# A change to a kernel

A Trainium2 kernel in Tile for eight cores. Each change is traced through the code before it is run; then its result is given, and at the end why.

## The inputs

From the reference program:

~~~python
kernel_name = 'mk_cond_seq_d2_seqx_r4_c2bbf0'
~~~

The reference program's inputs, by name, type and shape, before any split over the cores:

~~~text
x: bfloat16 [4, 512, 256]
cond_256: bfloat16 [4, 64]
L0_cond_Wd: bfloat16 [128, 256]
L0_cond_bd: bfloat16 [128]
L0_cond_Wu: bfloat16 [256, 128]
L0_cond_bu: bfloat16 [256]
L0_cond_Wdd: bfloat16 [32768, 64]
L0_cond_bdd: bfloat16 [32768]
L0_cond_Wdu: bfloat16 [32768, 64]
L0_cond_bdu: bfloat16 [32768]
L1_cond_attn_gamma_w: bfloat16 [256, 64]
L1_cond_attn_beta_w: bfloat16 [256, 64]
L1_cond_W_q: bfloat16 [256, 256]
L1_cond_W_k: bfloat16 [256, 256]
L1_cond_W_v: bfloat16 [256, 256]
L1_cond_W_o: bfloat16 [256, 256]
L1_cond_attn_alpha_w: bfloat16 [256, 64]
L1_cond_ffn_gamma_w: bfloat16 [256, 64]
L1_cond_ffn_beta_w: bfloat16 [256, 64]
L1_cond_gate_w: bfloat16 [1024, 256]
L1_cond_hidden_w: bfloat16 [1024, 256]
L1_cond_out_w: bfloat16 [256, 1024]
L1_cond_out_b: bfloat16 [256]
L1_cond_ffn_alpha_w: bfloat16 [256, 64]
~~~

## The kernel

This version passes the check below. Parts that the changes do not touch are left out, as marked.

~~~python
from contextlib import ExitStack
import concourse.bass as bass
from concourse import mybir
AF = mybir.ActivationFunctionType
ALU = mybir.AluOpType
AX = mybir.AxisListType
F32 = mybir.dt.float32
FR = mybir.dt.float32r
BF = mybir.dt.bfloat16
ALL8 = ("core_a", "core_b", "hbm")
P = 128
def input_shard_spec():
# ... lines 13 to 18 left out
        "L0_cond_Wd": (ALL8, None),
        "L0_cond_Wu": (ALL8, None),
    }
def kernel(tc, ins, outs):
    nc = tc.nc
    with ExitStack() as ctx:
        ctx.enter_context(nc.allow_low_precision(reason="bf16 operands, fp32 accumulation"))
        ctx.enter_context(nc.allow_non_contiguous_dma(reason="small strided loads"))
        sb = ctx.enter_context(tc.sbuf_pool(name="sb", bufs=1))
        ps = ctx.enter_context(tc.psum_pool(name="ps", bufs=1))
        def S2(shape, dt, name):
            return ps.tile(shape, dt, name=name, tag="st", bufs=2)
        def B1(shape, dt, name):
            return ps.tile(shape, dt, name=name, tag="x", bufs=3)
        oa = ps.tile([P, 512], F32, name="oa")
        rcvd = sb.tile([P, 8, 32], BF, name="rcvd")
        rcvu = sb.tile([P, 8, 32], BF, name="rcvu")
        ev = [sb.tile([P, 8, 256], BF, name=f"ev{t}") for t in range(2)]
        ctx.enter_context(tc.manual_schedule())
        V, A, T, G, SP = nc.vector, nc.scalar, nc.tensor, nc.gpsimd, nc.sync
        mm = T.matmul
        nc.scalar.preload_act_table_set("natural_log_exp_and_others")
        wdd = [sb.tile([P, 16, 64], BF, name=f"wdd{c}") for c in range(2)]
        wdu = [sb.tile([P, 16, 64], BF, name=f"wdu{c}") for c in range(2)]
        sdd = ins["L0_cond_Wdd"].rearrange("(p j) h -> p j h", j=32)
        sdu = ins["L0_cond_Wdu"].rearrange("(p j) h -> p j h", j=32)
        for c in range(2):
            SP.dma_start(out=wdd[c][:], in_=sdd[:, 16 * c:16 * c + 16, :])
        cond = ins["cond_256"]
        hb = sb.tile([8, P], BF, name="hb")
        V.memset(hb[:], 0.0)
        warm = sb.tile([P, P], BF, name="warm")
        V.memset(warm[:], 1.0)
        ident = sb.tile([P, P], BF, name="ident")
        V.memset(ident[:], 1.0)
        G.affine_select(ident[:], ident[:], pattern=[[-1, P]], compare_op=ALU.is_equal, fill=0.0, base=0, channel_multiplier=1)
        wd = sb.tile([16, 256], BF, name="wd")
        bdd = sb.tile([16, 256], BF, name="bdd")
        wu = sb.tile([32, P], BF, name="wu")
        bdu = sb.tile([32, P], BF, name="bdu")
        A.dma_start(out=wd[:], in_=ins["L0_cond_Wd"][:, :])
        A.dma_start(out=bdd[:], in_=ins["L0_cond_bdd"].rearrange("(n d) -> n d", d=256))
        for c in range(2):
            SP.dma_start(out=wdu[c][:], in_=sdu[:, 16 * c:16 * c + 16, :])
        G.dma_start(out=hb[0:4, 0:64], in_=cond[:, :])
        G.dma_start(out=hb[4:8, 64:128], in_=cond[:, :])
        G.dma_start(out=wu[:], in_=ins["L0_cond_Wu"][:, :])
        G.dma_start(out=bdu[:], in_=ins["L0_cond_bdu"].rearrange("(d n) -> d n", n=P))
        pid = SP.partition_id()
        half = pid % 2
        bat = pid // 2
        xs = [sb.tile([P, 2, 256], BF, name=f"xs{i}") for i in range(2)]
        x = ins["x"]
        SP.dma_start(out=xs[0][:], in_=x[0, bass.ds(half * 256, 256), :].rearrange("(t p) d -> p t d", p=P))
        SP.dma_start(out=xs[1][:], in_=x[0, bass.ds(256 - half * 256, 256), :].rearrange("(t p) d -> p t d", p=P))
        tb = sb.tile([P, 64], BF, name="tb")
        SP.dma_start(out=tb[:], in_=cond[bass.ds(bat, 1), :].rearrange("a h -> (a h)").partition_broadcast(P))
        bd = sb.tile([P, 2], BF, name="bd")
        for dup in range(2):
            A.dma_start(out=bd[64 * dup:64 * dup + 64, :], in_=ins["L0_cond_bd"].rearrange("(n two) -> n two", two=2))
        bur = sb.tile([1, 256], BF, name="bur")
        A.dma_start(out=bur[:], in_=ins["L0_cond_bu"].rearrange("(a d) -> a d", a=1))
        adw = sb.tile([P, 6, 2, 64], BF, name="adw")
        for i, nm in enumerate(["attn_gamma_w", "attn_beta_w", "attn_alpha_w", "ffn_gamma_w", "ffn_beta_w", "ffn_alpha_w"]):
            SP.dma_start(out=adw[:, i, :, :], in_=ins["L1_cond_" + nm].rearrange("(q two) h -> q two h", two=2))
        ob = sb.tile([P, 2], BF, name="ob")
        SP.dma_start(out=ob[:], in_=ins["L1_cond_out_b"].rearrange("(q two) -> q two", two=2))
        wn = {}
        for nm in ["W_q", "W_k", "W_v"]:
            t = sb.tile([P, 2, 256], BF, name="n" + nm)
            SP.dma_start(out=t[:], in_=ins["L1_cond_" + nm].rearrange("(oh op) d -> op oh d", op=P))
            wn[nm] = t
        wo = sb.tile([P, 2, 256], BF, name="wo")
        SP.dma_start(out=wo[:], in_=ins["L1_cond_W_o"].rearrange("(q two) d -> q two d", two=2))
        gw = sb.tile([P, 8, 256], BF, name="gw")
        hw = sb.tile([P, 8, 256], BF, name="hw")
        ow = sb.tile([P, 2, 1024], BF, name="ow")
        id10 = sb.tile([32, 32], BF, name="id10")
        identf = sb.tile([P, P], FR, name="identf")
        onerow = sb.tile([1, 512], BF, name="onerow")
# ... lines 99 to 104 stand in the diff
        wkT = sb.tile([P, 2, 16, 32], FR, name="wkT")
        vaug = sb.tile([P, 4, 16, 17], BF, name="vaug")
        blk4 = sb.tile([P, 4], BF, name="blk4")
        blk = sb.tile([P, 4, 32], BF, name="blk")
        V.memset(zer[:], 0.0)
        V.memset(blk4[:], 1.0)
        G.affine_select(blk4[:], blk4[:], pattern=[[-32, 4]], compare_op=ALU.is_ge, fill=0.0, base=0, channel_multiplier=1)
        G.affine_select(blk4[:], blk4[:], pattern=[[32, 4]], compare_op=ALU.is_ge, fill=0.0, base=15, channel_multiplier=-1)
        V.tensor_scalar_mul(id10[:], ident[0:32, 0:32], 10.0)
        V.memset(onerow[:], 1.0)
        V.memset(eps[:], 1e-6)
        V.memset(blk[:], 0.0)
        V.memset(vaug[:, :, :, 16:17], 1.0)
# ... lines 118 to 123 stand in the diff
        def fill(n):
            for _ in range(n):
                mm(oa[:, 440:512], lhsT=warm[:], rhs=warm[:, 0:72], start=True, stop=True, skip_group_check=True)
        fill(30)
        hT = sb.tile([P, 8], BF, name="hT")
        hypd = oa[:, 0:128].rearrange("p (n r b) -> p n r b", n=16, r=2)
        wT = [sb.tile([P, P, 16], BF, name=f"wT{k}") for k in range(2)]
        def hyp_tp(k, c):
            src = (wdd, wdu)[k][c]
            for hh, cp, al in ((0, V.tensor_copy, S2), (1, A.copy, B1)):
                tp = al([P, 4, P], BF, f"tp{k}{c}{hh}")
                for i in range(4):
                    T.transpose(tp[:, i, :], src[:, 8 * hh + 2 * i:8 * hh + 2 * i + 2, :].rearrange("p a h -> p (a h)"), ident[:])
                cp(wT[k][:, :, 8 * c + 4 * hh:8 * c + 4 * hh + 4], tp[:].rearrange("p i q -> p q i"))
        def bc4(ap, k, n):
            return ap.unsqueeze(2).to_broadcast([k, n, 4])
        hyp_tp(0, 0)
        hyp_tp(0, 1)
        hps = B1([P, 8], BF, "hps")
        T.transpose(hps[:], hb[:], ident[0:8, 0:8])
        V.tensor_copy(hT[:], hps[:])
        for r in range(2):
            mm(hypd[:, :, r, :], lhsT=wd[:, r::2], rhs=bc4(id10[0:16, 0:16], 16, 16), start=(r == 0), stop=False)
            mm(hypd[:, :, r, :], lhsT=bdd[:, r::2], rhs=bc4(ident[0:16, 0:16], 16, 16), start=False, stop=False)
        hyp_tp(1, 0)
        for n in range(16):
            mm(hypd[:, n, :, :], lhsT=wT[0][:, 8 * n:8 * n + 8, :].rearrange("p a b -> p (a b)"), rhs=hT[:], start=False, stop=(n == 15))
        sndd = sb.tile([P, 4, 2, 32], BF, name="sndd")
        sndu = sb.tile([P, 4, 2, 32], BF, name="sndu")
        V.tensor_scalar_mul(
            sndd[:], hypd.rearrange("p n r b -> p b (n r)").unsqueeze(2).to_broadcast([P, 4, 2, 32]), 0.1)
        cc = ctx.enter_context(tc.collective(
            replica_groups=[list(range(8))], shared_outs=[rcvd[:], rcvu[:], ev[0][:], ev[1][:]], sems=4))
        cs = cc.sems
        inc = cc.remote_dma_broadcast_einops(rcvd[:], sndd[:].rearrange("p b e f -> p (b e) f"), remote_sem=cs[0], rearrange="R p S f -> S p R f")
        cc.wait_inc(cs[0], inc, acquire=[rcvd[:]])
        hyp_tp(1, 1)
        hypu_t = B1([P, 512], F32, "hypu")
        hypu = hypu_t[:, 0:128].rearrange("p (d n b) -> p d n b", d=16, n=2)
        for dl2 in range(2):
            for par in range(2):
                o = hypu[64 * dl2:64 * dl2 + 64, :, par, :]
                mm(o, lhsT=wu[:, par::2], rhs=bc4(id10[:, dl2::2], 32, 16), start=(par == 0), stop=False, skip_group_check=True)
                mm(o, lhsT=bdu[:, par::2], rhs=bc4(ident[0:32, dl2:32:2], 32, 16), start=False, stop=False, skip_group_check=True)
        xT = [sb.tile([P, 2, 256], BF, name=f"xT{i}") for i in range(2)]
        for i in range(2):
            xp = B1([P, 2, 256], BF, f"xp{i}")
            for t in range(2):
                for r in range(2):
                    T.transpose(xp[:, r, P * t:P * t + P], xs[i][:, t, r::2], ident[:])
            (V.tensor_copy, A.copy)[i](xT[i][:], xp[:])
        for dl in range(16):
            mm(hypu[:, dl, :, :], lhsT=wT[1][:, 8 * dl:8 * dl + 8, :].rearrange("p a b -> p (a b)"), rhs=hT[:], start=False, stop=True, skip_group_check=True)
        V.tensor_scalar_mul(
            sndu[:], hypu.rearrange("p d n b -> p b (d n)").unsqueeze(2).to_broadcast([P, 4, 2, 32]), 0.1)
        inc = cc.remote_dma_broadcast_einops(rcvu[:], sndu[:].rearrange("p b e f -> p (b e) f"), remote_sem=cs[1], rearrange="R p S f -> S p R f")
        cc.wait_inc(cs[1], inc, acquire=[rcvu[:]])
        G.dma_start(out=gw[:], in_=ins["L1_cond_gate_w"].rearrange("(c p) d -> p c d", p=P))
        G.dma_start(out=hw[:], in_=ins["L1_cond_hidden_w"].rearrange("(c p) d -> p c d", p=P))
# ... lines 183 to 189 stand in the diff
                    for dup in range(2):
                        mm(dn[par][64 * dup:64 * dup + 64, 256 * i:256 * i + 256], lhsT=rd[:, 2 * par + r::4], rhs=xT[i][:, r, :],
                           start=(r == 0 and i == 0), stop=True, skip_group_check=True)
# ... lines 193 to 229 stand in the diff
            for r in range(2):
                mm(up[:, r, :], lhsT=ru[64 * r:64 * r + 64, par::2], rhs=dnT[par][64 * r:64 * r + 64, :], start=False, stop=True, skip_group_check=True)
        for r in range(2):
            A.activation(sq[r][:], up[:, r, :], AF.Square)
        def w_tp(nm, src, cp, dst, view):
            tp = B1([P, 2, 2, P], BF, "t" + nm)
            for a in range(2):
                for b in range(2):
                    T.transpose(tp[:, a, b, :], src(a, b), ident[:])
            cp(dst, view(tp))
        wvT = sb.tile([P, 2, 256], FR, name="wvT")
        woT = sb.tile([P, 2, 2, P], BF, name="woT")
        heads = lambda tp: tp[:].rearrange("p r o (h e) -> p r (o h) e", e=16)
        w_tp("q", lambda r, oh: wn["W_q"][:, oh, r::2], A.copy, wqT[:, :, :, 0:16], heads)
# ... lines 244 to 359 stand in the diff
        h2 = [sb.tile([P, 2, P], BF, name=f"h2{t}") for t in range(2)]
        aT = [sb.tile([P, 8, P], BF, name=f"aT{t}") for t in range(2)]
# ... lines 362 to 367 stand in the diff
                x2.extend(B1([P, 512], F32, f"x2p{t}") for t in range(2))
            for t in range(2):
                ts = slice(P * t, P * t + P)
                for r in range(2):
                    mm(x2[t][:, P * r:P * r + P], lhsT=identf[:], rhs=x1T[:, r, ts], start=(r == 0), stop=True, skip_group_check=True)
                for r in range(2):
                    mm(x2[t][:, P * r:P * r + P], lhsT=woT[:, 0, r, :], rhs=oT[0][:, ts], start=False, stop=True, skip_group_check=True)
        def proj_b():
            for t in range(2):
                ts = slice(P * t, P * t + P)
# ... lines 378 to 419 stand in the diff
                V.scalar_tensor_tensor(h2a[:, t, r, :], x2v[:, r, :], ada[:, GF, r:r + 1], rs2[:, t], op0=ALU.mult, op1=ALU.mult)
            for r in range(2):
                V.tensor_scalar_add(h2[t][:, r, :], h2a[:, t, r, :], ada[:, BF_, r:r + 1])
        def post5(x2, t):
            x2v = x2[:, 0:256].rearrange("p (r q) -> p r q", r=2)
# ... lines 425 to 431 stand in the diff
        bad = sb.tile([P, 1], BF, name="bad")
        badi = sb.tile([1, 1], mybir.dt.int32, name="badi")
        V.tensor_reduce(mn[:], ssum[:].rearrange("p g t j -> p (g t j)"), axis=AX.X, op=ALU.min)
        V.tensor_scalar(bad[:], mn[:], 1e-30, None, op0=ALU.is_lt)
        badp = oa[0:1, 400:401]
        mm(badp, lhsT=bad[:], rhs=ones[:, 0:1], start=True, stop=True)
        V.tensor_copy(badi[:], badp)
        fill(8)
        for t in range(2):
            post2(x2[t], t)
            fill(4)
        flag = nc.values_load(badi[0:1, 0:1])
        with tc.If(flag > 0):
            kst = sb.tile([P, 512], FR, name="kst")
            qst = sb.tile([P, 256], FR, name="qst")
            qAs = sb.tile([P, 256], FR, name="qAs")
            vst = sb.tile([P, 4, 4, 17], BF, name="vst")
            mexp = sb.tile([P, 2, P], BF, name="mexp")
            ons = sb.tile([P, 2, 4, 16], BF, name="ons")
            V.memset(mexp[:], 0.0)
            with tc.For_i(0, 4, 1) as gi:
                V.tensor_copy(kst[:], kT[:, bass.ds(gi, 1), :].rearrange("p a k -> p (a k)").bitcast(F32))
                V.tensor_copy(qst[:], qT[:, bass.ds(gi, 1), :].rearrange("p a k -> p (a k)").bitcast(F32))
                V.tensor_copy(vst[:], vaug[:, :, bass.ds(gi * 4, 4), :])
                for j in range(4):
                    pr = slice(32 * j, 32 * j + 32)
                    s_ = S2([P, 2, 512], F32, f"s{j}")
                    for t in range(2):
                        mm(s_[:, t, :], lhsT=qst[pr, P * t:P * t + P], rhs=kst[pr, :], start=True, stop=True)
                    V.tensor_reduce(mexp[:, :, 32 * j + 16:32 * j + 17], s_[:], axis=AX.X, op=ALU.max, negate=True)
                qq = oa[:, 0:256]
                mm(qq, lhsT=identf[:], rhs=qst[:], start=True, stop=True)
                for t in range(2):
                    mm(qq[:, P * t:P * t + P], lhsT=mexp[:, t, :], rhs=ident[:], start=False, stop=True, skip_group_check=True)
                A.copy(qAs[:], qq)
                for j in range(4):
                    pr = slice(32 * j, 32 * j + 32)
                    st = S2([P, 4, 256], F32, f"sf{j}")
                    for kt in range(4):
                        mm(st[:, kt, :], lhsT=kst[pr, P * kt:P * kt + P], rhs=qAs[pr, :], start=True, stop=True)
                    pt = sb.tile([P, 4, 256], BF, name=f"pf{j}", tag="pf", bufs=1)
                    A.activation(pt[:], st[:], AF.Exp, scale=0.25)
                    for t in range(2):
                        for kt in range(4):
                            mm(og[:, t, j, :], lhsT=pt[:, kt, P * t:P * t + P], rhs=vst[:, kt, j, :], start=(kt == 0), stop=(kt == 3))
                V.reciprocal(rc[:, 0], og[:, :, :, 16])
                V.tensor_tensor(ons[:], og[:, :, :, 0:16], rc[:, 0].unsqueeze(3).to_broadcast([P, 2, 4, 16]), op=ALU.mult)
                V.tensor_copy(on[:, :, bass.ds(gi * 64, 64)], ons[:].rearrange("p t j e -> p t (j e)"))
            for ih in range(2):
# ... lines 481 to 494 stand in the diff
                for c in range(4):
                    for r in range(2):
                        mm(gh[:, k, c, :], lhsT=w[r][:, 4 * c4 + c, :], rhs=h2[t][:, r, :], start=(r == 0), stop=(r == 1))
            c_ = slice(4 * c4, 4 * c4 + 4)
            A.activation(sg[t][:, c_, :], gh[:, 0], AF.Silu)
            V.tensor_tensor(aT[t][:, c_, :], gh[:, 1], sg[t][:, c_, :], op=ALU.mult)
        fin = [oa[:, 256 * t:256 * t + 256] for t in range(2)]
        cpy = []
        def down(t, c4):
            op = fin[t]
            if c4 == 0:
                for r in range(2):
                    mm(op[:, r::2], lhsT=x2b[:, t, r, :], rhs=identf[:], start=(r == 0), stop=False, skip_group_check=True)
            for c in range(4):
                mm(op.rearrange("p (q r) -> p r q", r=2), lhsT=aT[t][:, 4 * c4 + c, :], rhs=owT[c4][:, c, :, :], start=False, stop=(c4 == 1 and c == 3), skip_group_check=True)
            if c4 == 1:
                cpy.append(A.copy(mine[t][:], op))
                inc = cc.remote_dma_broadcast_einops(ev[t][:], mine[t][:], remote_sem=cs[2 + t], repeat="R p f -> S p R f")
                cc.wait_inc(cs[2 + t], inc, acquire=[ev[t][:]])
        fill(24)
        gate_hid(0, 0)
        gate_hid(0, 1)
        down(0, 0)
        gate_hid(1, 0)
        down(0, 1)
        gate_hid(1, 1)
        down(1, 0)
        down(1, 1)
        st0 = SP.dma_start(out=out[0], in_=ev[0][:])
        tc.add_manual_dep(st0.ins, cpy[1].ins.name, mybir.DependencyInfo(mybir.DependencyClass.Sync, mybir.DependencyReason.DATA), reason="second gather first")
        SP.dma_start(out=out[1], in_=ev[1][:])
~~~

## The check

Each version is built for the chip and then run in the instruction-level simulator with its race detector on. The run must end, and the outputs must be finite and agree with the reference within bounds. A version can fail by a data race, a semaphore race, a deadlock, NaN or inf, wrong values, a read of memory that it has not written, or a refusal by the build. The simulator fills memory that was never written with NaN and refuses most reads of bytes that still belong to an earlier tile. Tile gives a tile its slot at its first write; tiles of one tag take their slots in the order in which the code first writes them, while other ready work may be reordered; a deadlock over slots is found when the kernel is built.

## Change 1, to the kernel above

~~~diff
--- before.py
+++ after.py
@@ -99,6 +99,8 @@
         ones = warm
         eps = sb.tile([P, 1], F32, name="eps")
         onecol = sb.tile([P, 1], F32, name="onecol")
+        win = sb.tile([P, 1], F32, name="win")
+        mean_w = sb.tile([P, P], BF, name="mean_w")
         negm = sb.tile([P, 1], F32, name="negm")
         zer = sb.tile([P, 2, 16, 16], F32, name="zer")
         wqT = sb.tile([P, 2, 16, 32], FR, name="wqT")
@@ -118,6 +120,8 @@
         V.tensor_copy(identf[:], ident[:])
         V.reduce_sum(onecol[:], ident[:].rearrange("p (j i) -> p j i", i=32)[:, :, 16], axis=AX.X)
         V.tensor_scalar_mul(negm[:], onecol[:], -1.005)
+        V.tensor_scalar_mul(win[:], onecol[:], 300.0)
+        V.memset(mean_w[:], 1.0 / 256)
         V.tensor_copy(blk[:, :, 16], blk4[:])
         V.tensor_copy(wqT[:, :, :, 16:32], zer[:])
         A.copy(wkT[:, :, :, 16:32], zer[:])
@@ -183,7 +187,10 @@
         G.dma_start(out=ow[:], in_=ins["L1_cond_out_w"].rearrange("(q two) d -> q two d", two=2))
         rd = rcvd[:].rearrange("p c f -> p (c f)")
         dn = [B1([P, 512], F32, f"dn{par}") for par in range(2)]
-        fill(6)
+        up = S2([P, 2, 512], F32, "up")
+        for r in range(2):
+            for i in range(2):
+                mm(up[:, r, 256 * i:256 * i + 256], lhsT=ident[:], rhs=xT[i][:, r, :], start=(i == 0), stop=True, skip_group_check=True)
         for r in range(2):
             for i in range(2):
                 for par in range(2):
@@ -193,37 +200,20 @@
         dnT = [sb.tile([P, 512], BF, name=f"dnT{par}") for par in range(2)]
         V.tensor_scalar(dnT[0][:], dn[0][:], bd[:, 0:1], 0.0, op0=ALU.add, op1=ALU.max)
         A.activation(dnT[1][:], dn[1][:], AF.Relu, bias=bd[:, 1:2])
-        up = S2([P, 2, 512], F32, "up")
-        for r in range(2):
-            mm(up[:, r, :], lhsT=bur[:, r::2], rhs=onerow[:], start=True, stop=True)
-            for t in range(4):
-                mm(up[:, r, P * t:P * t + P], lhsT=xs[t // 2][:, t % 2, r::2], rhs=ident[:], start=False, stop=True, skip_group_check=True)
+        for r in range(2):
+            mm(up[:, r, :], lhsT=bur[:, r::2], rhs=onerow[:], start=False, stop=True, skip_group_check=True)
         adm = sb.tile([P, 6, 2, 64], BF, name="adm")
         V.tensor_tensor(adm[:], adw[:], tb[:].unsqueeze(1).unsqueeze(1).to_broadcast([P, 6, 2, 64]), op=ALU.mult)
         ada = sb.tile([P, 6, 2], F32, name="ada")
-        beta = sb.tile([P, 2, 2], FR, name="beta")
         fob = sb.tile([P, 2], F32, name="fob")
         GA, BA, AA, GF, BF_, AF_ = range(6)
         V.reduce_sum(ada[:], adm[:], axis=AX.X)
-        V.tensor_copy(beta[:], ada[:, BA, :].unsqueeze(2).to_broadcast([P, 2, 2]))
         V.tensor_tensor(fob[:], ob[:], ada[:, AF_, :], op=ALU.mult)
         for r in range(2):
             V.tensor_scalar_mul(wo[:, r, :], wo[:, r, :], ada[:, AA, r:r + 1])
         gwT = [sb.tile([P, 8, P], BF, name=f"gwT{r}") for r in range(2)]
         hwT = [sb.tile([P, 8, P], BF, name=f"hwT{r}") for r in range(2)]
         owT = [sb.tile([P, 4, 2, P], BF, name=f"owT{i}") for i in range(2)]
-        def ffn_tp(k, i, cp):
-            tp = B1([P, 8, P], BF, f"tpf{k}{i}")
-            if k < 2:
-                src, dst = ((gw, gwT), (hw, hwT))[k]
-                for c in range(8):
-                    T.transpose(tp[:, c, :], src[:, c, i::2], ident[:])
-                cp(dst[i][:], tp[:])
-            else:
-                for c in range(4):
-                    for r in range(2):
-                        T.transpose(tp[:, 2 * c + r, :], ow[:, r, P * (4 * i + c):P * (4 * i + c) + P], ident[:])
-                cp(owT[i][:], tp[:].rearrange("p (c r) q -> p c r q", r=2))
         ru = rcvu[:].rearrange("p c f -> p (c f)")
         sq = [sb.tile([P, 512], BF, name=f"sq{r}") for r in range(2)]
         for par in range(2):
@@ -244,116 +234,28 @@
         w_tp("k", lambda r, oh: wn["W_k"][:, oh, r::2], V.tensor_copy, wkT[:, :, :, 0:16], heads)
         ms = B1([P, 512], F32, "ms")
         for r in range(2):
-            mm(ms[:], lhsT=ones[:], rhs=sq[r][:], start=(r == 0), stop=(r == 1))
-        lg = sb.tile([P, 512], F32, name="lg")
+            mm(ms[:], lhsT=mean_w[:], rhs=sq[r][:], start=(r == 0), stop=(r == 1))
         rs = sb.tile([P, 512], F32, name="rs")
-        A.activation(lg[:], ms[:], AF.Ln, bias=eps[:], scale=1.0 / 256)
-        A.activation(rs[:], lg[:], AF.Exp, scale=-0.5)
-        w_tp("v", lambda r, oh: wn["W_v"][:, oh, r::2], V.tensor_copy, wvT[:], lambda tp: tp[:].rearrange("p r o c -> p r (o c)"))
-        ffn_tp(0, 0, V.tensor_copy)
-        ffn_tp(0, 1, A.copy)
-        w_tp("o", lambda ih, r: wo[:, r, P * ih:P * ih + P], A.copy, woT[:], lambda tp: tp[:])
         x1T = sb.tile([P, 2, 256], FR, name="x1T")
-        h1 = sb.tile([P, 2, 512], FR, name="h1")
+        h1 = sb.tile([P, 2, 512], F32, name="h1")
+        h1b = sb.tile([P, 2, 512], FR, name="h1b")
+        h1c = sb.tile([P, 2, 512], FR, name="h1c")
         hs = sb.tile([P, 2], F32, name="hs")
-        for r in range(2):
-            V.scalar_tensor_tensor(h1[:, r, :], up[:, r, :], ada[:, GA, r:r + 1], rs[:], op0=ALU.mult, op1=ALU.mult, accum_out=hs[:, r:r + 1])
-        hm = sb.tile([P, 2, 2], FR, name="hm")
-        V.tensor_scalar_mul(hm[:], hs[:].unsqueeze(2).to_broadcast([P, 2, 2]), -1.0 / 512)
+        hm = sb.tile([P, 2], F32, name="hm")
         kT = sb.tile([P, 4, 512], FR, name="kT")
         qT = sb.tile([P, 4, 256], FR, name="qT")
         qA = [sb.tile([P, 256], FR, name=f"qA{g}") for g in range(4)]
-        kbias = sb.tile([P, 4], F32, name="kbias")
         ksq = [sb.tile([P, 512], BF, name=f"ksq{g}") for g in range(4)]
         qsq = [sb.tile([P, 256], BF, name=f"qsq{g}") for g in range(4)]
         R2 = sb.tile([P, 4], F32, name="R2")
         lnq = [sb.tile([P, 256], F32, name=f"lnq{g}") for g in range(4)]
-        kmb = oa[:, 412:420].rearrange("p (k two) -> p k two", two=2)
-        bb = oa[:, 400:412].rearrange("p (k two) -> p k two", two=2)
-        qvb = sb.tile([P, 6], F32, name="qvb")
-        def beta_terms():
-            for g in range(4):
-                for r in range(2):
-                    mm(bb[:, g, :], lhsT=wqT[:, r, 4 * g:4 * g + 4, :].rearrange("p a b -> p (a b)"), rhs=beta[:, r, :], start=(r == 0), stop=(r == 1))
-            for ih in range(2):
-                for r in range(2):
-                    mm(bb[:, 4 + ih, :], lhsT=wvT[:, r, P * ih:P * ih + P], rhs=beta[:, r, :], start=(r == 0), stop=(r == 1))
-            V.scalar_tensor_tensor(qvb[:, 0:4], onecol[:].to_broadcast([P, 4]), 260.0, bb[:, 0:4, 0], op0=ALU.mult, op1=ALU.add)
-            V.tensor_copy(qvb[:, 4:6], bb[:, 4:6, 0])
-        def prep_a(g, first=False):
-            kp = B1([P, 512], F32, f"kp{g}")
-            wk = [wkT[:, r, 4 * g:4 * g + 4, :].rearrange("p a b -> p (a b)") for r in range(2)]
-            for r in range(2):
-                mm(kp[:], lhsT=wk[r], rhs=h1[:, r, :], start=(r == 0), stop=(r == 1))
-            for r in range(2):
-                mm(kmb[:, g, :], lhsT=wk[r], rhs=hm[:, r, :], start=(r == 0), stop=(r == 1))
-            V.tensor_scalar_add(kbias[:, g:g + 1], kmb[:, g, 0:1], onecol[:])
-            V.tensor_scalar_add(kT[:, g, :], kp[:], kbias[:, g:g + 1])
-            qp = B1([P, 256], F32, f"qp{g}")
-            for r in range(2):
-                mm(qp[:], lhsT=wqT[:, r, 4 * g:4 * g + 4, :].rearrange("p a b -> p (a b)"), rhs=h1[:, r, 0:256], start=(r == 0), stop=(r == 1))
-            if first:
-                beta_terms()
-            V.tensor_scalar_add(qT[:, g, :], qp[:], qvb[:, g:g + 1])
-            if first:
-                A.activation(ksq[g][:], kT[:, g, :].bitcast(F32), AF.Square)
-                A.activation(qsq[g][:], qT[:, g, :].bitcast(F32), AF.Square)
-            else:
-                G.tensor_tensor(ksq[g][:], kT[:, g, :].bitcast(F32), kT[:, g, :].bitcast(F32), op=ALU.mult)
-                G.tensor_tensor(qsq[g][:], qT[:, g, :].bitcast(F32), qT[:, g, :].bitcast(F32), op=ALU.mult)
-        def prep_b(g):
-            kb = B1([P, 512], F32, f"kb{g}")
-            mm(kb[:], lhsT=blk[:].rearrange("p j i -> p (j i)"), rhs=ksq[g][:], start=True, stop=True)
-            V.reduce_max(R2[:, g:g + 1], kb[:], axis=AX.X)
-            qb = B1([P, 256], F32, f"qb{g}")
-            mm(qb[:], lhsT=blk[:].rearrange("p j i -> p (j i)"), rhs=qsq[g][:], start=True, stop=True)
-            A.activation(lnq[g][:], qb[:], AF.Ln, bias=eps[:], scale=R2[:, g:g + 1])
-            A.activation(lnq[g][:], lnq[g][:], AF.Exp, scale=0.5)
-            V.scalar_tensor_tensor(qA[g][:], lnq[g][:], negm[:], qT[:, g, :].bitcast(F32), op0=ALU.mult, op1=ALU.add)
-        def vproj(t2, cp):
-            vp = B1([P, 2, 256], F32, f"vp{t2}")
-            for t in range(2):
-                for r in range(2):
-                    tt = 2 * t2 + t
-                    mm(vp[:, t, :], lhsT=h1[:, r, P * tt:P * tt + P], rhs=wvT[:, r, :], start=(r == 0), stop=(r == 1))
-            cp(vaug[:, 2 * t2:2 * t2 + 2, :, 0:16], vp[:].rearrange("p t (h e) -> p t h e", e=16))
         on = sb.tile([P, 2, 256], BF, name="on")
         ssum = sb.tile([P, 4, 2, 4], F32, name="ssum")
         rc = sb.tile([P, 4, 2, 4], F32, name="rc")
         og = oa[:, 256:392].rearrange("p (t j e) -> p t j e", t=2, j=4)
+        oT = [sb.tile([P, 256], BF, name=f"oT{ih}") for ih in range(2)]
         pts = {}
-        def st_exp(p, c):
-            st = S2([P, 2, 2, 256], F32, f"st{p}{c}")
-            g = p // 2
-            for k2 in range(2):
-                for hh in range(2):
-                    j = 2 * (p % 2) + hh
-                    pr = slice(32 * j, 32 * j + 32)
-                    kt = 2 * c + k2
-                    mm(st[:, hh, k2, :], lhsT=kT[pr, g, P * kt:P * kt + P], rhs=qA[g][pr, :], start=True, stop=True)
-            pt = sb.tile([P, 2, 2, 256], BF, name=f"pt{p}{c}", tag="pt", bufs=5)
-            A.activation(pt[:], st[:], AF.Exp, scale=0.25)
-            pts[p, c] = pt
-        def pv(p):
-            for hh in range(2):
-                h = 2 * p + hh
-                for t in range(2):
-                    for kt in range(4):
-                        mm(og[:, t, h % 4, :], lhsT=pts[p, kt // 2][:, hh, kt % 2, P * t:P * t + P], rhs=vaug[:, kt, h, :], start=(kt == 0), stop=(kt == 3))
-        def norm(g):
-            V.tensor_scalar_max(ssum[:, g], og[:, :, :, 16], 1e-36)
-            V.reciprocal(rc[:, g], ssum[:, g])
-            V.tensor_tensor(
-                on[:, :, 64 * g:64 * g + 64].rearrange("p t (j e) -> p t j e", e=16),
-                og[:, :, :, 0:16], rc[:, g].unsqueeze(3).to_broadcast([P, 2, 4, 16]), op=ALU.mult)
-        oT = [sb.tile([P, 256], BF, name=f"oT{ih}") for ih in range(2)]
-        def o_tp(ih):
-            otp = B1([P, 256], BF, f"otp{ih}")
-            for t in range(2):
-                T.transpose(otp[:, P * t:P * t + P], on[:, t, P * ih:P * ih + P], ident[:])
-            V.tensor_scalar_add(oT[ih][:], otp[:], qvb[:, 4 + ih:5 + ih])
         sq2 = sb.tile([P, 2, 2, P], BF, name="sq2")
-        lg2 = sb.tile([P, 2, P], F32, name="lg2")
         rs2 = sb.tile([P, 2, P], F32, name="rs2")
         x2b = sb.tile([P, 2, 2, P], FR, name="x2b")
         h2a = sb.tile([P, 2, 2, P], F32, name="h2a")
@@ -362,6 +264,99 @@
         sg = [sb.tile([P, 8, P], BF, name=f"sg{t}") for t in range(2)]
         mine = [sb.tile([P, 256], BF, name=f"mine{t}") for t in range(2)]
         out = outs[0].rearrange("b l d -> (b l) d").rearrange("(R t p) d -> t p R d", t=2, p=P)
+        x2 = []
+        W = {}
+        ops = {}
+        def op(name, eng, dur, deps, fn, alloc=None, uses=(), avail=0.0):
+            ops[name] = dict(eng=eng, dur=dur, deps=list(deps), fn=fn, alloc=alloc, uses=list(uses), avail=avail)
+        def wk_(w, r, g):
+            return w[:, r, 4 * g:4 * g + 4, :].rearrange("p a b -> p (a b)")
+        def f_rs():
+            A.activation(rs[:], ms[:], AF.Ln, bias=eps[:])
+            A.activation(rs[:], rs[:], AF.Exp, scale=-0.5)
+        def f_h1(r):
+            V.scalar_tensor_tensor(h1[:, r, :], up[:, r, :], ada[:, GA, r:r + 1], rs[:], op0=ALU.mult, op1=ALU.mult, accum_out=hs[:, r:r + 1])
+        def f_hm(r):
+            V.tensor_scalar_mul(hm[:, r:r + 1], hs[:, r:r + 1], -1.0 / 512)
+        def f_tp(key, n, mk, dt=BF, shape=None):
+            W[key] = B1(shape, dt, key)
+            mk(W[key])
+        def f_ffn(k, i):
+            tp = W[f"tf{k}{i}"] = B1([P, 8, P], BF, f"tf{k}{i}")
+            if k < 2:
+                for c in range(8):
+                    T.transpose(tp[:, c, :], (gw, hw)[k][:, c, i::2], ident[:])
+            else:
+                for c in range(4):
+                    for r in range(2):
+                        T.transpose(tp[:, 2 * c + r, :], ow[:, r, P * (4 * i + c):P * (4 * i + c) + P], ident[:])
+        def f_ffnev(k, i, cp):
+            tp = W[f"tf{k}{i}"]
+            if k < 2:
+                cp((gwT, hwT)[k][i][:], tp[:])
+            else:
+                cp(owT[i][:], tp[:].rearrange("p (c r) q -> p c r q", r=2))
+        def f_wt(nm):
+            tp = W["tw" + nm] = B1([P, 2, 2, P], BF, "tw" + nm)
+            for a in range(2):
+                for b in range(2):
+                    src = wo[:, b, P * a:P * a + P] if nm == "o" else wn["W_v"][:, b, a::2]
+                    T.transpose(tp[:, a, b, :], src, ident[:])
+        def f_kp(g):
+            kp = W[f"kp{g}"] = B1([P, 512], F32, f"kp{g}")
+            for r in range(2):
+                mm(kp[:], lhsT=wk_(wkT, r, g), rhs=h1c[:, r, :], start=(r == 0), stop=(r == 1))
+        def f_qp(g):
+            qp = W[f"qp{g}"] = B1([P, 256], F32, f"qp{g}")
+            for r in range(2):
+                mm(qp[:], lhsT=wk_(wqT, r, g), rhs=h1b[:, r, 0:256], start=(r == 0), stop=(r == 1))
+        def f_sq(dst, src, g, n):
+            if g == 0:
+                A.activation(dst[g][:], W[n + "p0"][:], AF.Square)
+            else:
+                G.tensor_tensor(dst[g][:], src[:, g, :].bitcast(F32), src[:, g, :].bitcast(F32), op=ALU.mult)
+        def f_blk(key, src, n):
+            W[key] = B1([P, n], F32, key)
+            mm(W[key][:], lhsT=blk[:].rearrange("p j i -> p (j i)"), rhs=src[:], start=True, stop=True)
+        def f_ln(g):
+            A.activation(lnq[g][:], W[f"qb{g}"][:], AF.Ln, bias=eps[:], scale=R2[:, g:g + 1])
+            A.activation(lnq[g][:], lnq[g][:], AF.Exp, scale=0.5)
+        def f_v(t2):
+            vp = W[f"vp{t2}"] = B1([P, 2, 256], F32, f"vp{t2}")
+            for t in range(2):
+                for r in range(2):
+                    tt = 2 * t2 + t
+                    mm(vp[:, t, :], lhsT=h1b[:, r, P * tt:P * tt + P], rhs=wvT[:, r, :], start=(r == 0), stop=(r == 1))
+        def f_st(p, c):
+            st = W[f"st{p}{c}"] = S2([P, 2, 2, 256], F32, f"st{p}{c}")
+            g = p // 2
+            for k2 in range(2):
+                for hh in range(2):
+                    j = 2 * (p % 2) + hh
+                    pr = slice(32 * j, 32 * j + 32)
+                    kt = 2 * c + k2
+                    mm(st[:, hh, k2, :], lhsT=kT[pr, g, P * kt:P * kt + P], rhs=qA[g][pr, :], start=True, stop=True)
+        def f_ex(p, c):
+            pts[p, c] = sb.tile([P, 2, 2, 256], BF, name=f"pt{p}{c}", tag="pt", bufs=8)
+            A.activation(pts[p, c][:], W[f"st{p}{c}"][:], AF.Exp, scale=0.25)
+        def f_pv(p):
+            for hh in range(2):
+                h = 2 * p + hh
+                for t in range(2):
+                    for kt in range(4):
+                        mm(og[:, t, h % 4, :], lhsT=pts[p, kt // 2][:, hh, kt % 2, P * t:P * t + P], rhs=vaug[:, kt, h, :], start=(kt == 0), stop=(kt == 3))
+        def f_norm(g):
+            V.tensor_scalar_max(ssum[:, g], og[:, :, :, 16], 1e-36)
+            V.reciprocal(rc[:, g], ssum[:, g])
+            V.tensor_tensor(
+                on[:, :, 64 * g:64 * g + 64].rearrange("p t (j e) -> p t j e", e=16),
+                og[:, :, :, 0:16], rc[:, g].unsqueeze(3).to_broadcast([P, 2, 4, 16]), op=ALU.mult)
+        def f_otp(ih):
+            otp = W[f"otp{ih}"] = B1([P, 256], BF, f"otp{ih}")
+            for t in range(2):
+                T.transpose(otp[:, P * t:P * t + P], on[:, t, P * ih:P * ih + P], ident[:])
+        def f_oT(ih):
+            V.tensor_copy(oT[ih][:], W[f"otp{ih}"][:])
         x2 = []
         def proj_a():
             if not x2:
@@ -378,42 +373,125 @@
                 for r in range(2):
                     mm(x2[t][:, P * r:P * r + P], lhsT=woT[:, 1, r, :], rhs=oT[1][:, ts], start=False, stop=True, skip_group_check=True)
                 A.activation(sq2[:, t], x2[t][:, 0:256].rearrange("p (r q) -> p r q", r=2), AF.Square)
-        prep_a(0, True)
-        V.tensor_copy(x1T[:], up[:, :, 0:256])
-        vproj(0, V.tensor_copy)
-        ffn_tp(1, 0, A.copy)
-        prep_b(0)
-        prep_a(1)
-        vproj(1, V.tensor_copy)
-        ffn_tp(1, 1, A.copy)
-        def ow_scale(r):
-            G.tensor_scalar_mul(ow[:, r, :], ow[:, r, :], ada[:, AF_, r:r + 1])
-        ow_scale(0)
-        extra = {
-            0: lambda: (prep_b(1), prep_a(2)),
-            1: lambda: (prep_b(2), ow_scale(1)),
-            2: lambda: prep_a(3),
-            3: lambda: prep_b(3),
-            5: lambda: ffn_tp(2, 0, V.tensor_copy),
-            6: lambda: (ffn_tp(2, 1, V.tensor_copy), o_tp(0), proj_a()),
-        }
-        for p in range(9):
-            if p < 8:
-                st_exp(p, 0)
-                st_exp(p, 1)
-            if p >= 1:
-                pv(p - 1)
-                if p % 2 == 0:
-                    norm(p // 2 - 1)
-            if p in extra:
-                extra[p]()
+        CP = {"A": A.copy, "V": V.tensor_copy}
+        op("rs", "A", 1.3, [], f_rs, uses=["ms"])
+        for r in range(2):
+            op(f"h1{r}", "V", .66, ["rs"], lambda r=r: f_h1(r), uses=["up"])
+            op(f"hm{r}", "V", .07, [f"h1{r}"], lambda r=r: f_hm(r))
+            op(f"h1c{r}", "V", .40, [f"hm{r}"], lambda r=r: V.tensor_scalar_add(h1c[:, r, :], h1[:, r, :], hm[:, r:r + 1]))
+            op(f"h1b{r}", "A", .57, [f"h1{r}"], lambda r=r: A.activation(h1b[:, r, :], h1[:, r, :], AF.Identity, bias=ada[:, BA, r:r + 1]))
+        op("x1T", "A", .50, ["h11"], lambda: A.copy(x1T[:], up[:, :, 0:256]), uses=["up"])
+        op("twv", "T", .28, [], lambda: f_wt("v"), alloc="x")
+        op("wv", "A", .50, ["twv"], lambda: A.copy(wvT[:], W["twv"][:].rearrange("p r o c -> p r (o c)")), uses=["twv"])
+        op("two", "T", .28, [], lambda: f_wt("o"), alloc="x")
+        op("wo", "A", .50, ["two"], lambda: A.copy(woT[:], W["two"][:]), uses=["two"])
+        FE = {(0, 0): "A", (0, 1): "A", (1, 0): "A", (1, 1): "A", (2, 0): "V", (2, 1): "V"}
+        for r in range(2):
+            op(f"ows{r}", "V", .35, [], lambda r=r: V.tensor_scalar_mul(ow[:, r, :], ow[:, r, :], ada[:, AF_, r:r + 1]), avail=4.8)
+        for (k, i), e in FE.items():
+            op(f"tf{k}{i}", "T", .53, ["ows0", "ows1"] if k == 2 else [], lambda k=k, i=i: f_ffn(k, i), alloc="x", avail=(1.2, 3.0, 4.8)[k])
+            op(f"ff{k}{i}", e, .9 if e == "A" else .6, [f"tf{k}{i}"], lambda k=k, i=i, e=e: f_ffnev(k, i, CP[e]), uses=[f"tf{k}{i}"])
+        for g in range(4):
+            first = g == 0
+            op(f"kp{g}", "T", .55, ["h1c0", "h1c1"], lambda g=g: f_kp(g), alloc="x")
+            op(f"qp{g}", "T", .30, ["h1b0", "h1b1"], lambda g=g: f_qp(g), alloc="x")
+            op(f"ksq{g}", "A" if first else "G", .57 if first else 1.25, ["kp0" if first else f"kT{g}"], lambda g=g: f_sq(ksq, kT, g, "k"), uses=["kp0"] if first else [])
+            op(f"qsq{g}", "A" if first else "G", .31 if first else .7, ["qp0" if first else f"qT{g}"], lambda g=g: f_sq(qsq, qT, g, "q"), uses=["qp0"] if first else [])
+            op(f"kT{g}", "V", .66, [f"kp{g}"] + (["ksq0"] if first else []), lambda g=g: V.tensor_scalar_add(kT[:, g, :], W[f"kp{g}"][:], onecol[:]), uses=[f"kp{g}"])
+            op(f"qT{g}", "V", .39, [f"qp{g}"] + (["qsq0"] if first else []), lambda g=g: V.tensor_scalar_add(qT[:, g, :], W[f"qp{g}"][:], win[:]), uses=[f"qp{g}"])
+            op(f"kb{g}", "T", .27, [f"ksq{g}"], lambda g=g: f_blk(f"kb{g}", ksq[g], 512), alloc="x")
+            op(f"qb{g}", "T", .14, [f"qsq{g}", f"kb{g}"], lambda g=g: f_blk(f"qb{g}", qsq[g], 256), alloc="x")
+            op(f"R2{g}", "V", .60, [f"kb{g}"], lambda g=g: V.reduce_max(R2[:, g:g + 1], W[f"kb{g}"][:], axis=AX.X), uses=[f"kb{g}"])
+            op(f"ln{g}", "A", .9, [f"R2{g}", f"qb{g}"], lambda g=g: f_ln(g), uses=[f"qb{g}"])
+            op(f"qA{g}", "V", .40, [f"ln{g}", f"qT{g}"], lambda g=g: V.scalar_tensor_tensor(qA[g][:], lnq[g][:], negm[:], qT[:, g, :].bitcast(F32), op0=ALU.mult, op1=ALU.add))
+        for t2 in range(2):
+            op(f"vp{t2}", "T", .55, ["h1b0", "h1b1", "wv"], lambda t2=t2: f_v(t2), alloc="x")
+            op(f"vv{t2}", "V", .60, [f"vp{t2}"], lambda t2=t2: V.tensor_copy(vaug[:, 2 * t2:2 * t2 + 2, :, 0:16], W[f"vp{t2}"][:].rearrange("p t (h e) -> p t h e", e=16)), uses=[f"vp{t2}"])
+        prev = None
+        for p in range(8):
+            for c in range(2):
+                op(f"st{p}{c}", "T", .32, [f"kT{p // 2}", f"qA{p // 2}"] + ([prev.replace("ex", "st")] if prev else []), lambda p=p, c=c: f_st(p, c), alloc="st")
+                op(f"ex{p}{c}", "A", .91, [f"st{p}{c}"] + ([prev] if prev else []), lambda p=p, c=c: f_ex(p, c), alloc="pt", uses=[f"st{p}{c}"])
+                prev = f"ex{p}{c}"
+            op(f"pv{p}", "T", .42, [f"ex{p}0", f"ex{p}1", "vv0", "vv1"] + ([f"norm{p // 2 - 1}"] if p >= 2 else []), lambda p=p: f_pv(p), uses=[f"ex{p}0", f"ex{p}1"])
+            if p % 2:
+                op(f"norm{p // 2}", "V", .62, [f"pv{p}"], lambda p=p: f_norm(p // 2))
+        op("otp0", "T", .14, ["norm1"], lambda: f_otp(0), alloc="x")
+        op("oT0", "V", .26, ["otp0"], lambda: f_oT(0), uses=["otp0"])
+        op("pra", "T", .9, ["oT0", "x1T", "wo"] + [f"qA{g}" for g in range(4)] + ["vv1"] + [f"ff{k}{i}" for k, i in FE], proj_a)
+        op("end", "T", 0.0, ["norm3", "pra"], lambda: None)
+        def schedule():
+            LAT = {("T", "T"): 0.03, ("V", "V"): 0.1, ("A", "A"): 0.15, ("G", "G"): 0.1}
+            succ = {n: [] for n in ops}
+            for n, o in ops.items():
+                for d in o["deps"]:
+                    succ[d].append(n)
+            prio = {}
+            def path(n):
+                if n not in prio:
+                    prio[n] = ops[n]["dur"] + max((path(m) + 0.2 for m in succ[n]), default=0.0)
+                return prio[n]
+            for n in ops:
+                path(n)
+            users = {}
+            for n, o in ops.items():
+                for u in o["uses"]:
+                    users.setdefault(u, []).append(n)
+            rings = {"x": [None, None, "ms"], "st": [None, "up"], "pt": [None] * 8}
+            free = {"T": 0.3, "V": 0.3, "A": 0.0, "G": 0.0}
+            end = {}
+            todo = set(ops)
+            order = []
+            def start(n):
+                o = ops[n]
+                t = max(free[o["eng"]], o["avail"])
+                for d in o["deps"]:
+                    if d not in end:
+                        return None
+                    t = max(t, end[d] + LAT.get((ops[d]["eng"], o["eng"]), 0.2))
+                if o["alloc"]:
+                    old = rings[o["alloc"]][0]
+                    if old:
+                        for u in users.get(old, []):
+                            if u not in end:
+                                return None
+                            t = max(t, end[u] + 0.15)
+                return t
+            while todo:
+                best = None
+                for e in free:
+                    cand = [(start(n), n) for n in todo if ops[n]["eng"] == e]
+                    cand = [(t, n) for t, n in cand if t is not None]
+                    if not cand:
+                        continue
+                    ts, top = min(cand, key=lambda c: (-prio[c[1]], c[0], c[1]))
+                    fit = [(t, n) for t, n in cand if t + ops[n]["dur"] <= ts + 0.12]
+                    if fit:
+                        ts, top = min(fit, key=lambda c: (-prio[c[1]], c[0], c[1]))
+                    if best is None or (ts, -prio[top], top) < best[0]:
+                        best = ((ts, -prio[top], top), ts, top)
+                _, ts, n = best
+                o = ops[n]
+                gap = ts - free[o["eng"]]
+                if o["alloc"]:
+                    rings[o["alloc"]].pop(0)
+                    rings[o["alloc"]].append(n)
+                free[o["eng"]] = end[n] = ts + o["dur"]
+                todo.remove(n)
+                order.append((ts, n, gap))
+            return order
+        for ts, n, gap in schedule():
+            o = ops[n]
+            if o["eng"] == "T" and gap > 0.25 and (ts < 9.5):
+                fill(min(int(gap / 0.05), 24))
+            o["fn"]()
         def post2(x2, t):
             ms2 = x2[:, 256:384]
             for r in range(2):
-                mm(ms2, lhsT=ones[:], rhs=sq2[:, t, r, :], start=(r == 0), stop=(r == 1))
+                mm(ms2, lhsT=mean_w[:], rhs=sq2[:, t, r, :], start=(r == 0), stop=(r == 1))
         def post3(x2, t):
-            A.activation(lg2[:, t], x2[:, 256:384], AF.Ln, bias=eps[:], scale=1.0 / 256)
-            A.activation(rs2[:, t], lg2[:, t], AF.Exp, scale=-0.5)
+            A.activation(rs2[:, t], x2[:, 256:384], AF.Ln, bias=eps[:])
+            A.activation(rs2[:, t], rs2[:, t], AF.Exp, scale=-0.5)
         def post4(x2, t):
             x2v = x2[:, 0:256].rearrange("p (r q) -> p r q", r=2)
             for r in range(2):
@@ -425,7 +503,8 @@
             for r in range(2):
                 V.tensor_scalar_add(x2b[:, t, r, :], x2v[:, r, :], fob[:, r:r + 1])
         fill(8)
-        o_tp(1)
+        f_otp(1)
+        f_oT(1)
         fill(8)
         proj_b()
         mn = sb.tile([P, 1], F32, name="mn")
@@ -481,14 +560,18 @@
                 otp = oa[:, 0:128].bitcast(BF)
                 for t in range(2):
                     T.transpose(otp[:, P * t:P * t + P], on[:, t, P * ih:P * ih + P], ident[:])
-                V.tensor_scalar_add(oT[ih][:], otp, qvb[:, 4 + ih:5 + ih])
+                V.tensor_copy(oT[ih][:], otp)
             proj_a()
             proj_b()
             for t in range(2):
                 post2(x2[t], t)
-        for f in (post3, post4, post5):
-            for t in range(2):
-                f(x2[t], t)
+        for t in range(2):
+            post3(x2[t], t)
+        nc.scalar.preload_act_table_set("silu_and_others")
+        for t in range(2):
+            post4(x2[t], t)
+        for t in range(2):
+            post5(x2[t], t)
         def gate_hid(t, c4):
             gh = S2([P, 2, 4, P], F32, f"gh{t}{c4}")
             for k, w in enumerate((gwT, hwT)):
~~~

### Trace

1. Hunks in order.
- h1: new SBUF tiles `win` and `mean_w`.
- h2: `win` = 300·onecol, `mean_w` = 1/256.
- h3: `fill(6)` goes; `up` (tag "st", 2 banks) is first written here, from `xT`.
- h4: bias into `up` with start=False; `beta` and `ffn_tp` go.
- - h5: `ms` through `mean_w`, `h1b`/`h1c` added, `kmb`/`bb`/`qvb` go, old helpers go.
- h6: an `ops` table and its functions; tag "pt" rises from 5 to 8 bufs.
- h7: dependencies, the `schedule()` list scheduler, `post2`/`post3` reworked.
- h8: `f_otp(1)`, `f_oT(1)`.
- h9: slow-path `oT` becomes a plain copy; a "silu_and_others" preload is added.

2. Constants. `V.memset(mean_w[:], 1.0 / 256)` is exact in bf16. `win` reads `onecol` after the `reduce_sum` that writes it. `ones = warm` stays for `badp`. Closed.

3. `up` accumulation. Bank r gets i=0 at columns 0:256 with start=True, then i=1 at 256:512 with start=False. Does the second add to stale data? The Trainium skill's PSUM page says a first matmul clears the bits of the whole bank over the quadrants written. M=128 covers all four, so i=1 finds clear bits and overwrites. The bias (K=1, 512 columns, start=False) then adds everywhere, as do the `ru` matmuls. Values: `xT[i][:, r, P*t:]` is the transpose of `xs[i][:, t, r::2]`, and column 256i+128t is the old `P * (2i+t)`. Same numbers.

4. Slot of `up`. The "st" tiles before it are the hh=0 halves of tp00, tp01, tp10, tp11. `up` is the fifth and takes tp10's slot, already copied by V. Next "st" takes tp11's slot, the one after takes `up`'s. The model `"st": [None, "up"]` agrees. PSUM: oa 1 + st 2×2 + x 3 = 8 banks, unchanged.

5. RMS statistics. Old: Ln(ms/256 + eps). New: ms already divided, `A.activation(rs[:], ms[:], AF.Ln, bias=eps[:])`, then Exp in place. Is the in-place pair ordered? ScalarE alone does not make read-after-write safe, but tile dependencies carry the semaphore, exactly between these two tracked accesses. `rs2` has the same form, and `post2` also uses `mean_w`. No scale is applied twice.

6. Key side. Old kT = wk·h1 + wk·hm + onecol. New `h1c = h1 + hm[:, r]`, with hm = -hs/512 and hs summed over 512 tokens; then kT = kp + onecol. Equal by linearity. Row 16 of each 32 is 0+1, because `wkT[..., 16:32]` is zero.

7. Query and value side. `h1b = h1 + ada[:, BA, r]`, so q carries wq·beta and v carries wv·beta. Row 16 of q is 300. With softmax weights summing to 1, beta in v equals the former addition in `oT`. Both paths drop that addition: `f_oT` and the slow path's `V.tensor_copy(oT[ih][:], otp)`. Is any path left adding it twice or never? The slow path reads `vaug` through `vst`, so it has beta once. Closed.

8. Window 300 with scale 0.25. The exponent is at most 75 by Cauchy–Schwarz with factor 1.005: e^75 ≈ 3.7e32. A sum of 512 gives about 1.9e35, under 3.4e38; its reciprocal is about 5e-36, still normal. v would have to exceed 1000 to overflow, and v is a projection of a normalised row. Underflow goes to `is_lt` 1e-30 as before, with a wider margin. In the slow path s contains 300, mexp subtracts the maximum with 300 in it, and row 16 becomes -max(qk). Correct.

9. First-group squares. `f_sq` at g=0 reads `kp0`/`qp0` from PSUM. It differs from kT/qT only in row 16. `blk` comes from `blk4`, which covers rows 32j..32j+15, so row 16 never counts. For g>0 GpSimd reads SBUF kT/qT, legal. kT0 depends on ksq0, so both readers of kp0 are emitted before its release.

10. Ring "x". Before the ops the last three tiles are tq, tk, ms: `[None, None, "ms"]` matches, and tq, tk have their copies already. Trips: first alloc takes tq's slot, second tk's, third needs `rs` (user of ms) emitted. Middle: an alloc over kp1 needs kT1 emitted; over kb needs R2; over qb needs ln; over vp needs vv; over tf needs ff; over twv/two needs wv/wo. Can a reader need a later x tile? ln{g} needs R2{g}, hence kb{g}, but `qb{g}` lists `kb{g}` as a dependency, so kb is allocated first. No other reader waits on another x tile. No cycle.

11. `pra` allocates x2p0 and x2p1 without `alloc`. Are all other x tiles and readers emitted? Its list holds oT0 (otp0, norm1, hence st00 and kT0, vv0), wo, all qA (ln, qT, R2, kb, ksq, kT), vv1 and every ff. Every x op is an ancestor. Afterwards only otp1 follows, taking the third slot, so x2p0 and x2p1 survive until `post5`.

12. Rings "st" and "pt". st01 needs h10, h11 and x1T, all listed as users of "up". Then st10 takes st00's slot after ex00, and so on to st71 after ex61. `prev` chains st and ex in order. The ninth pt, ex40, needs pv0; pv0 needs ex00, ex01, vv0, vv1, none behind ex40. pv7 needs norm2, norm2 needs pv5. `schedule()` therefore always finds a candidate. Names break ties, so every core gets one order.

13. Emission. An op enters `order` only when its dependencies are in `end`, so each writer is traced before its reader: W["kp0"] before ksq0, wvT before vp, ow scaling before tf2x, pts before pv. Lambdas bind loop values by default arguments. `down` sets its own local `op`.

14. Fills between ops write oa[:, 440:512] with start=True, clearing bits of oa's bank. Can that break og? Each `f_pv` group runs kt=0..3 whole within one op and fills come only before an op. Only bits are cleared, not data, and V reads of the bank are ordered by the bank-level dependency. Norm order: `pv{p}` for p≥2 waits for `norm{p//2-1}`, so og columns are not overwritten early.

15. Transposes. f_wt "v": a=r, b=oh; "o": a=ih, b=r. Both as before. f_ffn matches `ffn_tp`.

16. Space. Added: h1b and h1c 8 KiB, pt 6 KiB, mean_w 256 B; removed lg 2 KiB and lg2 1 KiB. The visible tiles come to roughly 169 KiB per partition, well under 208 KiB.

17. Operand rules. h1c is written as float32r by V and h1b as float32r by A with a [P,1] fp32 bias; both feed float32r matmuls against float32r weights. `AF.Identity` is a cheap function, and the skill's ScalarE page puts cheap functions such as copy and identity in every set.

18. The preload. It follows `post3`, the last Ln/Exp. Printed later ScalarE work is Silu and copies; `post4` and `post5` print only V work. The Trainium skill does not name "silu_and_others", so the name's existence is a residual risk.

19. Forecast. No fault was met. The riskiest new access is st01 taking the slot of `up`, which x1T must still read; `uses=["up"]` on h1 and x1T closes it in the emitted order. Second is the x ring around `pra`, closed by its dependency list. The version should pass, with small risk in the table-set name and the numeric bounds.

Verdict before the run: it passes the check (chance of passing: 85 in 100).

### Result

The version read memory that it had not written, or went out of bounds.

~~~text
concourse.bass_interp.WorkerFailure: Worker process crashed during simulation: 1 (exit code 1), 2 (exit code 1), 3 (exit code 1), 4 (exit code 1), 5 (exit code 1), 6 (exit code 1), 7 (exit code 1), 8 (exit code 1)
Worker 1 raised RuntimeError: Attempt to read data for psum tensor oa_100 (id: 1) accessed memory that's partially uninitialized
(The other workers' errors are in this exception's `raised`, and on stderr.)
~~~

## Trying a fix

The message says that a read of PSUM tensor `oa` (`oa_100`, `id: 1`; worker 1) covered bytes partly unwritten; it names no instruction. `f_norm` reads all of `og`, four heads in `oa[:, 256:392]`. `f_pv(p)` writes only two, `h % 4` = 0 and 1 for even p, 2 and 3 for odd p. The change declares `norm{p // 2}` with the one dependency `pv{p}`, p odd, and no printed op depends on `pv0`. Its priority is therefore its own 0.42, far below `pv1`, so `schedule()` may emit `pv1`, then `norm0`, then `pv0`. Step 14 checked only pv after norm. Groups 1 to 3 have the same slip, where the columns would be stale. A repair must put both halves before each norm. The shared norm declaration does this for all four groups and also raises the even ops' priority.

~~~diff
--- before.py
+++ after.py
@@ -416,5 +416,5 @@
             op(f"pv{p}", "T", .42, [f"ex{p}0", f"ex{p}1", "vv0", "vv1"] + ([f"norm{p // 2 - 1}"] if p >= 2 else []), lambda p=p: f_pv(p), uses=[f"ex{p}0", f"ex{p}1"])
             if p % 2:
-                op(f"norm{p // 2}", "V", .62, [f"pv{p}"], lambda p=p: f_norm(p // 2))
+                op(f"norm{p // 2}", "V", .62, [f"pv{p - 1}", f"pv{p}"], lambda p=p: f_norm(p // 2))
         op("otp0", "T", .14, ["norm1"], lambda: f_otp(0), alloc="x")
         op("oT0", "V", .26, ["otp0"], lambda: f_oT(0), uses=["otp0"])
~~~

Every norm is now emitted after all four heads of `og` are written, and the next group's pv ops still wait for that norm. No cycle appears: the added parents need only earlier exponentials, the values and the previous norm, and pt slots are reused after eight allocations. No tile or space is added. The emission order may shift, but the ring checks still govern it. What remains is a fault hidden behind this read, or the numeric bounds. Chance of passing: 88 in 100.

The patched version was refused by the build.

~~~text
(Matmult: I-1242)Source Kernel "test_kernel:timed_kernel"File "kernel.py",line 590 [INTERNAL_ERROR] [NCC_IXCG864] ISA check failed - Please open a support ticket at https:/issues/new. You may also be able to obtain more information using the 'XLA_IR_DEBUG' and 'XLA_HLO_DEBUG' environment variables.
~~~

### A second try, on top of the first

The first fault is gone: the unwritten read of `oa` no longer shows, and a build refusal does. `NCC_IXCG864` names a `Matmult`, `I-1242`, at line 590, but no violated rule. The last hunk starts at new line 560 and has 18 lines. Counting on through `gate_hid` and `down` puts 590 at `mm(op[:, r::2], lhsT=x2b[:, t, r, :], rhs=identf[:], ...)`. It is the only printed float32r matmul whose output steps by two, from an odd column for r=1. Change 1 leaves its text alone and moves only the tiles around it, so the trigger is not proved; the operand form is the likely reason. The following matmuls of `down` write the same stepped columns from bf16. A bf16 `x2b` with `ident` gives the residual that form; `mine` is bf16 already.

~~~diff
--- before.py
+++ after.py
@@ -258,5 +258,5 @@
         sq2 = sb.tile([P, 2, 2, P], BF, name="sq2")
         rs2 = sb.tile([P, 2, P], F32, name="rs2")
-        x2b = sb.tile([P, 2, 2, P], FR, name="x2b")
+        x2b = sb.tile([P, 2, 2, P], BF, name="x2b")
         h2a = sb.tile([P, 2, 2, P], F32, name="h2a")
         h2 = [sb.tile([P, 2, P], BF, name=f"h2{t}") for t in range(2)]
@@ -588,5 +588,5 @@
             if c4 == 0:
                 for r in range(2):
-                    mm(op[:, r::2], lhsT=x2b[:, t, r, :], rhs=identf[:], start=(r == 0), stop=False, skip_group_check=True)
+                    mm(op[:, r::2], lhsT=x2b[:, t, r, :], rhs=ident[:], start=(r == 0), stop=False, skip_group_check=True)
             for c in range(4):
                 mm(op.rearrange("p (q r) -> p r q", r=2), lhsT=aT[t][:, 4 * c4 + c, :], rhs=owT[c4][:, c, :, :], start=False, stop=(c4 == 1 and c == 3), skip_group_check=True)
~~~

The refused matmul becomes a bf16 one, like its neighbours on the same `op` columns. Its start flags, order and dependencies stay, and `x2b` shrinks by 1 KiB per partition. The residual is rounded to bf16 once more before the sum that `mine` rounds anyway, which costs a little accuracy. The larger risk is that the message gives no rule: if the refusal does not come from the float32r form, it returns here or at another matmul. Chance of passing: 50 in 100.

The patched version passed the check.

The pass confirms that `norm` needed both pv ops, and that the bf16 residual matmul is accepted within the bounds; no chip ran it. Which rule refused the float32r form stays unproven. `x2b` gives up float32r precision; contiguous float32r columns, reordered in `A.copy(mine[t][:], op)`, are an untested alternative. The second try says that the first fault is gone, but a refusal by the build showed nothing about the read of `oa`; only the passing run shows that the read no longer fails. That try also says that change 1 "moves only the tiles around it"; it also rewrites the order of operations and adds a preload before it.

## Why change 1 failed

The rule is in the code of `schedule()`: an op is emitted only after the names in its `deps` and, if it allocates, after the users of the tile whose slot it takes; beyond that only modelled times, priority and, on a tie, the name choose. Before the change, the loop called `pv(p - 1)` in order and then `norm`, so program order protected these lines.

The second refusal shows no rule. With the scheduler repaired, the build rejected a matmul whose text the change had left alone, and accepted its bf16 form. That makes the float32r form a likely trigger in this version, but not a proved one: the same edit shrinks `x2b` and so may move other tiles. It names no limit and does not show why the kernel before the change was accepted.

The wrong order is in the program itself, so a chip (not run) would normalise leftover PSUM data.

The trace in hindsight. Step 14 went wrong. It closed og with "`pv{p}` for p≥2 waits for `norm{p//2-1}`, so og columns are not overwritten early". That tests the write after the read, not whether both writers precede the read. Step 13 claimed "each writer is traced before its reader" without setting og's writers against `norm`'s list. Step 12 saw that `ex40` needs `pv0`, but used this only to rule out a deadlock.

Two printed lines showed it: the `op` line of `norm{p // 2}` under `if p % 2`, and the deps of `pv{p}`, which hold no other pv. The deps alone do not bear out step 14's claim of no early overwrite either: they would let a delayed `pv0` follow `pv2`, which waits for `norm0` but not for `pv0`.

Step 17 checked the operand rules of `h1b` and `h1c` only. The residual matmul in `down` was not looked at, and the kernel before the change passed with the same line. The patched version keeps the scheduler and changes one dependency list, the dtype of `x2b` and one identity operand.

To carry over. When straight-line emission is replaced by a list scheduler, take each op that reads a buffer and check that every op writing part of what it reads is always emitted before it, through `deps` or the slot rule. Check too that no op that overwrites those bytes for another use can be emitted between those writes and the read. An op without successors has only its own duration as priority and is the first suspect.
